# A change to a kernel

A Trainium2 kernel in raw Bass. Each change is traced through the code before it is run; then its result is given, and at the end why.

## The inputs

The reference program's inputs, by name, type and shape:

~~~text
L0_attn_x: float32 [4, 2048, 512]
L0_attn_w_qkv: float32 [1536, 512]
L0_attn_w_out: float32 [512, 512]
L0_attn_b_out: float32 [512]
L0_attn_random_features: float32 [64, 32]
L0_ffn_W_fc: float32 [2048, 512]
L0_ffn_ln_w: float32 [2048]
L0_ffn_ln_b: float32 [2048]
L0_ffn_W_proj: float32 [512, 2048]
~~~

## The kernel

This version passes the check below. Parts that the changes do not touch are left out, as marked.

~~~python
from contextlib import ExitStack
import numpy as np
import concourse.bass as bass
from concourse import mybir
F32 = mybir.dt.float32
F16 = mybir.dt.float16
BF16 = mybir.dt.bfloat16
I32 = mybir.dt.int32
ALU = mybir.AluOpType
ACT = mybir.ActivationFunctionType
AX = mybir.AxisListType
ABSMAX = bass.bass_isa.ReduceOp.max
P = 128
D = 512
KD = D // P
HEADS = 16
DH = D // HEADS
NF = 64
HID = 2048
NJ = HID // P
B, SEQ = 4, 2048
TOK = 512
SUB = TOK // P
TB = SEQ // TOK
PAIRS = HEADS // 2
SLOTS = 5
XS = 2 * KD * TOK
LN_EPS = 1e-5
VC = 65
GAMMA_EPS = 1e-6
DEN_EPS = 1e-6
X_UP = 2.0 ** 8
W_UP = 2.0 ** 8
# ... lines 34 to 36 left out
G_UP = 2.0 ** 5
# ... lines 38 to 41 left out
    for part in range(2):
# ... lines 43 to 48 left out
    pick = np.zeros((6, 2 * P), np.float32)
# ... lines 50 to 52 left out
def build_program(nc, x, w_qkv, w_out, b_out, rf, w_fc, ln_w, ln_b, w_proj, c_ident, c_sel, c_heads, c_pick, out):
# ... lines 54 to 56 left out
    with ExitStack() as ctx:
        def sb(name, shape, dt):
            return ctx.enter_context(nc.sbuf_tensor(name, shape, dt))
        def sem(name):
            return ctx.enter_context(nc.semaphore(name))
        xT = sb("xT", [P, SLOTS * XS], F16)
        wqkv = sb("wqkv", [P, 2, KD, 3 * D], F16)
        wo = sb("wo", [P, 2, KD, D], F16)
        wfc = sb("wfc", [P, KD, HID], BF16)
        wpj = sb("wpj", [P, NJ, D], BF16)
        S = sb("S", [P, TB * SUB * D], F32)
        A_bc = sb("A_bc", [P, D], F32)
        B_bc = sb("B_bc", [P, D], F32)
        bo_h = sb("bo_h", [P, D], F32)
        rfb = sb("rfb", [P, 2, 4 * NF], F16)
        nsel = sb("nsel", [P, PAIRS, P], BF16)
        heads16 = sb("heads16", [P, 2 * KD], F16)
        ident16 = sb("ident16", [P, P], F16)
        ident32 = sb("ident32", [P, P], F32)
        ones16 = sb("ones16", [P, 2], F16)
        wn = sb("wn", [P, NJ], F32)
        sc = sb("sc", [P, 16], F32)
        S_W, S_O, S_RF, S_E, S_NK, S_NS, S_CO, S_CR = range(8)
        col = lambda i: sc[:, i:i + 1]
        ARENA = 37376
        arena = sb("arena", [P, ARENA // 4], F32)
        def at(off, n, dt=F32):
            size = 4 if dt in (F32, I32) else 2
            v = arena[:, off // 4:(off + n * size) // 4]
            return v if dt == F32 else v.bitcast(dt)
        R = 0
# ... lines 88 to 96 left out
        KVQ = 16640
        qkT = at(KVQ, 2 * KD * TOK, F16).rearrange("p (a g n) -> p a g n", a=2, g=KD)
        sqL = at(KVQ + 8192, 2 * TOK).rearrange("p (a n) -> p a n", a=2)
        sqh = at(KVQ + 12288, KD * TOK, F16).rearrange("p (g n) -> p g n", g=KD)
        sql = at(KVQ + 16384, KD * TOK, F16).rearrange("p (g n) -> p g n", g=KD)
        gbuf = at(KVQ, 2 * TOK).rearrange("p (a n) -> p a n", a=2)
        accg = at(KVQ + 4096, TOK)
# ... lines 104 to 115 stand in the diff
            "p a (g n) -> p a g n", g=KD)
        yb = xat
        xhl = sb("xhl", [P, 2, 2, D], F16)
        kvs = sb("kvs", [P, PAIRS * P], F32)
        th = kvs[:, 0:D]
        kvb = sb("kvb", [P, PAIRS, P], F32)
        xres = kvb[:, :, :].rearrange("p a b -> p (a b)").rearrange("p (a n) -> p a n", a=2)
# ... lines 123 to 129 left out
        mhalf = sb("mhalf", [P, SUB], F32)
# ... lines 131 to 137 left out
        e2 = sb("e2", [P, SUB], F32)
        mm = sb("mm", [P, SUB], F32)
# ... lines 140 to 163 stand in the diff
        small = ps[2]
        proj = ps[3:5]
        feat = ps[5:7]
# ... lines 167 to 179 stand in the diff
        pe_t, t_ev = sem("pe_t"), sem("t_ev")
        p_full, p_free = sem("p_full"), sem("p_free")
        a_hi, a_sq, g_sqh, v_sql = sem("a_hi"), sem("a_sq"), sem("g_sqh"), sem("v_sql")
        pe_ssq, v_ssb, v_rt1, v_root, v_nk = sem("pe_ssq"), sem("v_ssb"), sem("v_rt1"), sem("v_root"), sem("v_nk")
        f_full, f_free, a_kp = sem("f_full"), sem("f_free"), sem("a_kp")
        pe_kv, v_kvz, v_kva = sem("pe_kv"), sem("v_kvz"), sem("v_kva")
        v_kvb0 = sem("v_kvb0")
        v_nh, v_nl, pe_nt, v_nt = sem("v_nh"), sem("v_nl"), sem("pe_nt"), sem("v_nt")
        pe_att, a_dn, v_num = sem("pe_att"), sem("a_dn"), sem("v_num")
        v_dt, v_rt, v_rr, g_mul, g_ah, v_al = (sem("v_dt"), sem("v_rt"), sem("v_rr"), sem("g_mul"), sem("g_ah"),
                                               sem("v_al"))
        pe_fc, a_g, g_free, a_gsq = sem("pe_fc"), sem("a_g"), sem("g_free"), sem("a_gsq")
        v_gh, v_gl, v_accs, g_accg = sem("v_gh"), sem("v_gl"), sem("v_accs"), sem("g_accg")
        pe_dn, a_yb, v_aph, v_apl, pe_st = sem("pe_dn"), sem("a_yb"), sem("v_aph"), sem("v_apl"), sem("pe_st")
        v_st, v_s3, v_s4, v_s5, g_rs, v_fr = (sem("v_st"), sem("v_s3"), sem("v_s4"), sem("v_s5"), sem("g_rs"),
                                              sem("v_fr"))
        v_y1, v_y, a_th, v_u, g_us, g_o = sem("v_y1"), sem("v_y"), sem("a_th"), sem("v_u"), sem("g_us"), sem("g_o")
        xr_in, o_out = sem("xr_in"), sem("o_out")
        sp_own, pe_own, a_own, g_own, v_own = sem("sp_own"), sem("pe_own"), sem("a_own"), sem("g_own"), sem("v_own")
        block = ctx.enter_context(nc.Block())
        def snap(engine, value):
            return value if isinstance(value, int) else engine.snap(value)
        def settle(engine, own):
            engine.sem_inc(own, 1)
        PU, FU = 64, 66
# ... lines 205 to 225 stand in the diff
                sp.dma_start(xln, x_v[ds(src, 1)].rearrange("a p s d -> p (a s) d")).then_inc(x_in, 16)
            def ffn_io(n):
                for s in range(SUB):
                    sp.wait_ge(g_o, 4 * n + s + 1)
                    settle(sp, sp_own)
                    sp.wait_ge(xr_in, 64 * n + 16 * s)
                    sp.dma_start(xres[:, s % 2, :], x_v[ds(n, 1), :, s, :].rearrange(
                        "a p d -> p (a d)")).then_inc(xr_in, 16)
                    if s:
                        sp.wait_ge(g_o, 4 * n + s + 2)
                        sp.dma_start(out_v[ds(n, 1), :, s - 1, :].rearrange("a p d -> p (a d)"),
                                     yb[:, s - 1, :]).then_inc(o_out, 16)
                sp.wait_ge(g_o, 4 * n + 4 + 2)
# ... lines 239 to 246 stand in the diff
                ffn_io(n0)
                if not last:
# ... lines 249 to 255 stand in the diff
            sp.wait_ge(o_out, 64 * B * TB)
        @block.tensor
# ... lines 258 to 273 stand in the diff
                for a in range(2):
                    for k in range(KD):
                        i = nc.tensor.transpose(t16[:, a * KD + k, :], xhl[:, s % 2, a, k * P:(k + 1) * P],
                                                ident16[:, :])
                i.then_inc(pe_t, 1)
# ... lines 279 to 282 left out
            def project_T(u, off, first, groups=range(KD), banks=None):
                for g in groups:
                    if banks is not None and g < 2:
                        pe.wait_ge(a_yb, banks + g + 1)
                    pe.wait_ge(p_free, u + g + 1)
                    o = proj[g % 2][:, :]
                    for i, (wa, xa) in enumerate(((0, 0), (0, 1), (1, 0))):
                        for k in range(KD):
                            c0 = first + g * P
                            ins = mm(o, wqkv[:, wa, k, c0:c0 + P], xmov(off, xa, k), i == 0 and k == 0,
                                     i == 2 and k == KD - 1)
                    ins.then_inc(p_full, 1)
            def project_v(u, off, s):
                pe.wait_ge(p_free, u + 4 + s + 1)
                o = proj[s % 2][:, :]
                for i, (wa, xa) in enumerate(((0, 0), (1, 0), (0, 1))):
                    for k in range(KD):
                        ins = mm(o, xT[:, ds(off + (xa * KD + k) * TOK + s * P, P)], wqkv[:, wa, k, 2 * D:3 * D],
                                 i == 0 and k == 0, i == 2 and k == KD - 1)
                ins.then_inc(p_full, 1)
            def square_sums(h4, r):
                pe.wait_ge(v_sql, h4 + 4 + 2)
                pe.wait_ge(v_ssb, r)
                for s in range(SUB):
                    for g in range(KD):
                        o = small[:, s * HEADS + g * 4:s * HEADS + g * 4 + 4]
                        mm(o, sqh[:, g, s * P:(s + 1) * P], heads16[:, 0:4], True, False)
                        ins = mm(o, sql[:, g, s * P:(s + 1) * P], heads16[:, 4:8], False, True)
# ... lines 311 to 399 left out
            def up(g0, off, j, i):
                pe.wait_ge(a_g, g0 + 1)
                for k in range(KD):
                    for a in range(2):
                        ins = mm(feat[i][:, :], wfc[:, k, ds(j * P, P)], xmov(off, a, k), k == 0 and a == 0,
                                 k == KD - 1 and a == 1)
                ins.then_inc(pe_fc, 1)
            def down_step(g0, n, j, i, first=False, last=False):
                pe.wait_ge(v_gl, g0 + 1 + 2)
                for s in range(SUB):
# ... lines 410 to 412 left out
                    ins = mm(down[s][:, :], gl[:, i, s * P:(s + 1) * P], wpj[:, ds(j, 1), :], False, last)
                ins.then_inc(pe_dn, 1)
            def ffn_sums(n):
                pe.wait_ge(v_apl, 2 * n + 2)
                pe.wait_ge(v_st, 2 * n)
                for s in range(SUB):
                    for q in range(2):
                        o = small[:, 2 * s + q:2 * s + q + 1]
                        mm(o, accp[:, 2 * q, s * P:(s + 1) * P], ones16[:, 0:1], True, False)
                        ins = mm(o, accp[:, 2 * q + 1, s * P:(s + 1) * P], ones16[:, 0:1], False, True)
                ins.then_inc(pe_st, 1)
            def ffn_tile(n, off, noff, first, last):
# ... lines 425 to 431 left out
                with pe.Fori(1, NJ // 2 - 1) as jj:
# ... lines 433 to 435 left out
                        down_step(g0 + j + i, n, j + i, i)
                for i in range(2):
# ... lines 438 to 448 stand in the diff
                    project_T(u, off, D, (1, 2, 3), banks=4 * n)
                    pe.wait_ge(a_yb, 4 * n + 4)
# ... lines 451 to 456 stand in the diff
                for s in (2, 3):
                    project_v(u, off, s)
                for s in range(SUB):
# ... lines 460 to 471 stand in the diff
                with pe.Fori(1, TB - 1) as t:
                    n = snap(pe, b * TB + t)
                    q_tile(b, t, n, snap(pe, b * PU + 28 + t * 8), snap(pe, b * FU + 34 + t * 8),
                           snap(pe, (n % SLOTS) * XS), snap(pe, ((n + 1) % SLOTS) * XS), False)
# ... lines 476 to 479 left out
                pe.wait_ge(f_free, FU * b + FU + 2)
# ... lines 481 to 485 left out
                pe.wait_ge(p_free, PU * b + PU + 2)
                pe.wait_ge(v_num, 32 * b + 32 + 2)
                pe.wait_ge(a_dn, 32 * b + 32 + 2)
                ffn_tile(n0, off0, snap(pe, ((n0 + 1) % SLOTS) * XS), True, False)
                with pe.Fori(1, TB - 1) as t:
                    n = snap(pe, b * TB + t)
                    ffn_tile(n, snap(pe, (n % SLOTS) * XS), snap(pe, ((n + 1) % SLOTS) * XS), False, False)
                ffn_tile_last = snap(pe, (n3 % SLOTS) * XS)
                ffn_tile(n3, ffn_tile_last, None, False, True)
                if last:
# ... lines 496 to 502 stand in the diff
        @block.scalar
# ... lines 504 to 526 stand in the diff
                act.wait_ge(p_full, u + g + 1)
                A(qkT[:, 0, g, :], proj[g % 2][:, :], ACT.Copy, scale=QK_DOWN).then_inc(a_hi, 1)
                act.wait_ge(v_sql, h4 + g + 1)
                A(sqL[:, g % 2, :], proj[g % 2][:, :], ACT.Square, scale=SQ_DOWN).then_inc(a_sq, 1)
            def exp_k(n, f, s, h):
                act.wait_ge(f_free, f + 2 * s + h + 3)
                v = kp[:, s % 2, h * D:(h + 1) * D]
                A(v, v, ACT.Exp, scale=col(S_E)).then_inc(a_kp, 1)
            def exp_q(n, f, p):
                act.wait_ge(f_full, f + p + 1)
                act.wait_ge(pe_att, 8 * n + p + 1)
                A(qp[:, p % 2, :], feat[p % 2][:, :], ACT.Exp, scale=col(S_E)).then_inc(f_free, 1)
            def denominators(n, p):
                act.wait_ge(pe_att, 8 * n + p + 1 + 2)
                if p % 2 == 0:
                    act.wait_ge(g_mul, 4 * n + p // 2 + 1)
# ... lines 543 to 557 left out
            def gelu_step(g0, i):
# ... lines 559 to 564 left out
                A(gsq[:, i, :], gbuf[:, i, :], ACT.Square).then_inc(a_gsq, 1)
            def tanh_step(e):
# ... lines 567 to 569 left out
                A(th, yb[:, ds(e % 4, 1), :].rearrange("p a d -> p (a d)"), ACT.Tanh, scale=0.5).then_inc(a_th, 1)
            def results(n, last):
                act.wait_ge(o_out, 64 * n)
                for s in ((2, 3, 0, 1) if last else range(SUB)):
                    act.wait_ge(pe_dn, 16 * n + 16 + 2)
                    A(yb[:, s, :], down[s][:, :], ACT.Copy).then_inc(a_yb, 1)
            def ffn_tile(n, prev, last):
                g0 = snap(act, 16 * n)
                with act.Fori(0, 2) as q:
                    for i in range(6):
                        gelu_step(g0 + 6 * q + 2 + i, i % 2)
                        if prev and i in (3, 5):
                            tanh_step(4 * n - 4 + 2 * q + i // 4)
# ... lines 583 to 589 stand in the diff
                    act.wait_ge(v_gl, 16 * n + 2)
                    act.wait_ge(g_accg, 16 * n + 2)
                    act.wait_ge(v_accs, 16 * n + 2)
                    act.wait_ge(a_gsq, 16 * n)
                for g in range(KD):
                    split_high(u, 32 * b + 4 * t, g, f)
                    if after_ffn and g:
                        tanh_step(4 * n - 4 + g - 1)
                    if not after_ffn and g == 2:
                        normalise(n + 1, 0)
                if after_ffn:
                    tanh_step(4 * n - 1)
# ... lines 602 to 613 stand in the diff
                with act.Fori(1, TB - 1) as t:
                    q_tile(b, t, snap(act, b * TB + t), snap(act, b * PU + 28 + t * 8), snap(act, b * FU + 34 + t * 8),
# ... lines 616 to 620 left out
                ffn_tile(n0, False, False)
                with act.Fori(1, TB - 1) as t:
                    ffn_tile(snap(act, b * TB + t), True, False)
                ffn_tile(n3, True, True)
                if last:
                    for q in range(SUB):
# ... lines 627 to 633 stand in the diff
        @block.gpsimd
# ... lines 635 to 646 stand in the diff
            def split_x(m, s):
                pool.wait_ge(pe_t, 4 * m + s + 1)
                pool.wait_ge(ln_xn, 4 * m + s + 1)
                settle(pool, g_own)
                g.tensor_scalar(xhl[:, s % 2, 0, :], xln[:, s, :], 1.0, 0.0, ALU.mult, ALU.add).then_inc(ln_hi, 1)
                pool.wait_ge(ln_hi, 4 * m + s + 1)
                g.tensor_tensor(xhl[:, s % 2, 1, :], xln[:, s, :], xhl[:, s % 2, 0, :],
                                ALU.subtract).then_inc(ln_lo, 1)
            def square_high(h4, r, gg):
# ... lines 656 to 658 left out
                g.tensor_scalar(sqh[:, gg, :], sqL[:, gg % 2, :], 1.0 / SQ_LIFT, 0.0, ALU.mult,
                                ALU.add).then_inc(g_sqh, 1)
            def attention_high(n, gg):
                pool.wait_ge(v_rr, 4 * n + gg + 1)
                pool.wait_ge(v_num, 8 * n + 2 * gg + 2 + 2)
# ... lines 664 to 695 left out
            def first_sum(n, g0):
                pool.wait_ge(a_g, g0 + 3)
                pool.wait_ge(v_apl, 2 * n)
                settle(pool, g_own)
                g.tensor_scalar(accg, gbuf[:, 0, :], 1.0, 0.0, ALU.mult, ALU.add).then_inc(g_accg, 1)
# ... lines 701 to 703 left out
            def ffn_tile(n, prev):
# ... lines 705 to 709 left out
                with pool.Fori(0, 2) as q:
                    for i in range(6):
                        sum_step(g0 + 6 * q + 2 + i, i % 2)
                        if prev and i in (3, 5):
# ... lines 714 to 723 stand in the diff
                    ffn_root(n - 1)
                    pool.wait_ge(pe_st, n)
                    settle(pool, g_own)
                for gg in range(KD):
                    square_high(h4, r, gg)
                    if after_ffn and gg:
                        finish(4 * n - 4 + gg - 1)
                if after_ffn:
# ... lines 732 to 742 stand in the diff
                q_tile(b, TB - 1, n3, False, True)
                ffn_tile(n0, False)
                with pool.Fori(1, TB) as t:
                    ffn_tile(snap(pool, b * TB + t), True)
                if last:
                    ffn_root(n3)
                    for q in range(SUB):
# ... lines 750 to 756 stand in the diff
        @block.vector
        def _(dve):
            v = nc.vector
            steps = [0]
            def then(ins):
# ... lines 762 to 835 stand in the diff
                    v.bn_stats(bst[:, s, :], xln[:, s, :]).then_inc(ln_st, 1)
                for s in range(SUB):
# ... lines 838 to 841 left out
                v.tensor_scalar(ve[:, :], mv[:, :, 1], LN_EPS, None, ALU.add).then_inc(ln_ve, 1)
            def x_scales(m):
                dve.wait_ge(ln_rstd, m + 1)
                v.tensor_scalar(xsc[:, :], rstd[:, :], X_UP, None, ALU.mult).then_inc(ln_sc, 1)
                v.scalar_tensor_tensor(xnb[:, :], mv[:, :, 0], -X_UP, rstd[:, :], ALU.mult, ALU.mult).then_inc(ln_sc, 1)
            def xT_out(m, soff, s):
# ... lines 848 to 857 stand in the diff
                                       ALU.subtract).then_inc(p_free, 1)
            def square_low(h4, g):
                dve.wait_ge(g_sqh, h4 + g + 1)
                v.scalar_tensor_tensor(sql[:, g, :], sqh[:, g, :], -SQ_LIFT, sqL[:, g % 2, :], ALU.mult,
                                       ALU.add).then_inc(v_sql, 1)
            def sums_out(r):
                dve.wait_ge(pe_ssq, r + 1)
                v.tensor_scalar(ssb[:, :], small[:, 0:SUB * HEADS], 2.0 ** -100, None, ALU.max).then_inc(v_ssb, 1)
            def roots(r):
# ... lines 867 to 869 left out
                dve.wait_ge(v_ssb, r + 1)
# ... lines 871 to 898 left out
            def add_kv(n, first):
                dve.wait_ge(pe_kv, 4 * n + 4 + 4)
                dve.wait_ge(v_kva, 2 * n)
                for j in range(2):
                    w = kvs[0:VC, j * D:(j + 1) * D]
                    if first:
                        v.tensor_copy(w, kvbank[j][0:VC, :]).then_inc(v_kva, 1)
                    else:
                        v.tensor_tensor(w, kvbank[j][0:VC, :], w, ALU.add).then_inc(v_kva, 1)
# ... lines 908 to 1038 left out
            def ffn_tile(n, prev, stats=False):
# ... lines 1040 to 1060 left out
                                silu_rows(4 * n - 4 + r, r)
                if stats:
# ... lines 1063 to 1069 stand in the diff
                h4 = 32 * b + 4 * t
                soff = snap(dve, ((n + 1) % SLOTS) * XS)
                e = 4 * n - 4
                if after_ffn:
                    split_sums(n - 1)
# ... lines 1075 to 1081 stand in the diff
                else:
                    x_stats(n + 1)
                for g in range(KD):
                    if after_ffn and g > 1:
# ... lines 1086 to 1117 left out
                v.tensor_scalar(nk[:, :], rsb[:, :], col(S_NK), None, ALU.mult).then_inc(v_nk, 1)
                v_out(n, u, 3)
                dve.wait_ge(v_nk, n + 1)
                for s in range(SUB):
# ... lines 1122 to 1133 stand in the diff
                           False, False)
                t = TB - 1
                q_tile(b, t, n3, snap(dve, b * PU + 28 + t * 8), snap(dve, b * FU + 34 + t * 8), False, True)
                attention_low(n3, 3)
                for s in range(SUB):
                    out_rows(snap(dve, b * PU + 60), 3 * SUB * D, s)
# ... lines 1140 to 1143 left out
                if last:
# ... lines 1145 to 1148 left out
                    for q in range(SUB):
                        y_rows(16 * b + 12 + q, q, n3 + 1)
# ... lines 1151 to 1157 stand in the diff
def bcast(ap, n):
    return ap.unsqueeze(len(ap.shape)).broadcast_to([*ap.shape, n])
# ... lines 1160 to 1182 left out
~~~

## The check

Each version is built for the chip and then run in the instruction-level simulator with its race detector on. The run must end, and the outputs must be finite and agree with the reference within bounds. A version can fail by a data race, a semaphore race, a deadlock, NaN or inf, wrong values, a read of memory that it has not written, or a refusal by the build. The simulator fills memory that was never written with NaN and refuses most reads of bytes that still belong to an earlier tile.

## Change 1, to the kernel above

~~~diff
--- before.py
+++ after.py
@@ -104,12 +104,6 @@
         accs = at(KVQ + 6144, TOK)
         gsq = sqL
         accp = sqh
-        stage_qkv = at(0, KD * 3 * D).rearrange("p (k n) -> p k n", k=KD)
-        stage_wo = at(24576, KD * D).rearrange("p (k n) -> p k n", k=KD)
-        neg_pj = at(0, NJ * D, BF16).rearrange("p (j n) -> p j n", j=NJ)
-        stage_fc = S[:, :].rearrange("p (k n) -> p k n", k=KD)
-        stage_pj = xT[:, XS:].bitcast(F32).rearrange("p (j n) -> p j n", j=NJ)
-        neg_fc = wpj[:, :, :].rearrange("p j n -> p (j n)").rearrange("p (k n) -> p k n", k=KD)
         xln = S[:, 0:SUB * D].rearrange("p (s n) -> p s n", s=SUB)
         xat = sb("xat", [P, SUB, D], F32)
         attT = xat[:, :, :].bitcast(F16).rearrange("p (a b) n -> p a (b n)", a=2).rearrange(
@@ -140,24 +134,29 @@
         fv = sb("fv", [P, SUB], F32)
         frs = sb("frs", [P, SUB], F32)
         fr = sb("fr", [P, SUB], F32)
+        region = [S[:, (c + 1) * SUB * D:(c + 2) * SUB * D] for c in range(3)] + [
+            xat[:, :, :].rearrange("p s n -> p (s n)")]
         mx = sb("mx", [P, 4], F32)
+        mq = sb("mq", [P, 3], F32)
         gm = sb("gm", [P, 4], F32)
         pw = sb("pw", [P, 4], F32)
         ip = sb("ip", [P, 4], F32)
-        gpart = xhl[:, 1, 0, 0:4 * NJ].bitcast(F32).rearrange("p (a n) -> p a n", a=2)
         gsum = sb("gsum", [P, 2], F32)
         thr = sb("thr", [P, 2], F32)
         nthr = sb("nthr", [P, 2], F32)
-        ones32 = xhl[:, 0, 0, 0:2 * P].bitcast(F32)
-        lnwb = yb[:, 0, 0:2 * NJ].rearrange("p (a j) -> p a j", a=2)
-        lnr = yb[:, 0, 64:64 + 4 * NJ].rearrange("p (a j) -> p a j", a=4)
-        lnp = yb[:, 0, 128:128 + 4 * NJ].bitcast(BF16)[:, 0:6 * NJ].rearrange("p (j c) -> p j c", c=6)
-        rfT = yb[:, 0, 256:256 + NF]
-        heads32 = yb[:, 0, 384:392]
-        junk = yb[:, 1:3, :]
-        ab6 = yb[0:6, 3, :]
-        pick = xhl[0:6, 1, 1, :].bitcast(F32).rearrange("p (a n) -> p a n", a=2)
-        sel32 = kvb
+        ones32 = sb("ones32", [P, P], F32)
+        flat = kvb[:, :, :].rearrange("p a b -> p (a b)")
+        ab6 = flat[0:6, 0:D]
+        pick = flat[0:6, D:D + 2 * P].rearrange("p (a n) -> p a n", a=2)
+        lnwb = flat[:, 768:768 + 2 * NJ].rearrange("p (a j) -> p a j", a=2)
+        lnr = flat[:, 800:800 + 2 * NJ].rearrange("p (a j) -> p a j", a=2)
+        lnp = flat[:, 832:832 + 3 * NJ].bitcast(BF16).rearrange("p (j c) -> p j c", c=6)
+        heads32 = flat[:, 880:880 + 2 * KD]
+        gpart = flat[:, 896:896 + 2 * NJ].rearrange("p (a n) -> p a n", a=2)
+        sel32 = at(KVQ + 16384, PAIRS * P).rearrange("p (a b) -> p a b", a=PAIRS)
+        rfT = at(R, NF)
+        ternary = (wfc[:, :, :].rearrange("p k n -> p (k n)"), wpj[:, :, :].rearrange("p j n -> p (j n)"))
+        RG = SUB * D
         ps = [ctx.enter_context(nc.psum_tensor(f"bank{i}", [P, 512], F32)) for i in range(8)]
         kvbank = ps[0:2]
         attbank = ps[0:2]
@@ -167,13 +166,13 @@
         tbank = ps[7]
         down = [ps[0], ps[1], ps[3], ps[4]]
         t16 = tbank[:, :].bitcast(F16).rearrange("p (a n) -> p a n", n=P)
-        ld_qkv, ld_wo, ld_fc, ld_pj = sem("ld_qkv"), sem("ld_wo"), sem("ld_fc"), sem("ld_pj")
-        ld_small = sem("ld_small")
+        ld = [sem(f"ld_region{c}") for c in range(4)]
+        ld_small, ld_rest = sem("ld_small"), sem("ld_rest")
         v_set = sem("v_set")
         g_const = sem("g_const")
         v_max, g_max, v_scale = sem("v_max"), sem("g_max"), sem("v_scale")
         a_gpart, v_gsum, pe_gsum, v_thr = sem("a_gpart"), sem("v_gsum"), sem("pe_gsum"), sem("v_thr")
-        a_whi, v_neg = sem("a_whi"), sem("v_neg")
+        a_whi, v_wlo, g_neg, v_tern = sem("a_whi"), sem("v_wlo"), sem("g_neg"), sem("v_tern")
         pe_ab, v_ab, pe_abc, v_abc = sem("pe_ab"), sem("v_ab"), sem("pe_abc"), sem("v_abc")
         x_in, ln_st, ln_mv, ln_ve, ln_rstd = sem("x_in"), sem("ln_st"), sem("ln_mv"), sem("ln_ve"), sem("ln_rstd")
         ln_sc, ln_xn, ln_hi, ln_lo = sem("ln_sc"), sem("ln_xn"), sem("ln_hi"), sem("ln_lo")
@@ -205,21 +204,23 @@
         ROOT_STEPS = 11
         @block.sync
         def _(sp):
-            sp.dma_start(stage_qkv, w_qkv.rearrange("(k p) n -> p k n", p=P)).then_inc(ld_qkv, 16)
-            sp.dma_start(stage_wo, w_out.rearrange("(k p) n -> p k n", p=P)).then_inc(ld_wo, 16)
-            sp.dma_start(ident32[:, :], c_ident).then_inc(ld_small, 16)
-            sp.dma_start(heads32, c_heads).then_inc(ld_small, 16)
-            sp.dma_start(sel32[:, :, :], c_sel.rearrange("p (a b) -> p a b", a=PAIRS)).then_inc(ld_small, 16)
+            for dst, src in ((ident32[:, :], c_ident), (heads32, c_heads), (lnwb[:, 0, :], ln_w),
+                             (lnwb[:, 1, :], ln_b)):
+                sp.dma_start(dst, src).then_inc(ld_small, 16)
             for h in range(4):
                 sp.dma_start(rfT[h * DH:(h + 1) * DH, :], rf).then_inc(ld_small, 16)
-            sp.dma_start(lnwb[:, 0, :], ln_w).then_inc(ld_small, 16)
-            sp.dma_start(lnwb[:, 1, :], ln_b).then_inc(ld_small, 16)
-            sp.dma_start(bo_h[:, :], b_out.rearrange("(a d) -> a d", a=1).partition_broadcast(P)).then_inc(ld_small, 16)
-            sp.dma_start(pick, c_pick.rearrange("q (a p) -> q a p", a=2)).then_inc(ld_small, 16)
-            sp.dma_start(stage_fc, w_fc.rearrange("(k p) n -> p k n", p=P)).then_inc(ld_fc, 16)
-            sp.dma_start(stage_pj, w_proj.rearrange("(j p) n -> p j n", p=P)).then_inc(ld_pj, 16)
-            sp.wait_ge(v_neg, 2)
             sp.dma_start(xln, x_v[0]).then_inc(x_in, 16)
+            for c in (1, 2, 0):
+                sp.dma_start(region[c].rearrange("p (k n) -> p k n", k=KD), w_qkv[:, c * D:(c + 1) * D].rearrange(
+                    "(k p) n -> p k n", p=P)).then_inc(ld[c], 16)
+            sp.dma_start(region[3].rearrange("p (k n) -> p k n", k=KD),
+                         w_out.rearrange("(k p) n -> p k n", p=P)).then_inc(ld[3], 16)
+            sp.dma_start(sel32, c_sel.rearrange("p (a b) -> p a b", a=PAIRS)).then_inc(ld_rest, 16)
+            sp.dma_start(bo_h[:, :], b_out.rearrange("(a d) -> a d", a=1).partition_broadcast(P)).then_inc(ld_rest, 16)
+            sp.dma_start(pick, c_pick.rearrange("q (a p) -> q a p", a=2)).then_inc(ld_rest, 16)
+            for i, c in enumerate((1, 2, 0, 3)):
+                sp.wait_ge(v_wlo, i + 1)
+                sp.dma_start(region[c], w_fc[c * P:(c + 1) * P, :]).then_inc(ld[c], 16)
             def load_x(m):
                 src = snap(sp, m % (B * TB))
                 sp.wait_ge(ln_lo, 4 * m)
@@ -239,8 +240,6 @@
                 sp.dma_start(out_v[ds(n, 1), :, SUB - 1, :].rearrange("a p d -> p (a d)"),
                              yb[:, SUB - 1, :]).then_inc(o_out, 16)
             def row(b, last):
-                with sp.Fori(1, TB) as t:
-                    load_x(snap(sp, b * TB + t + 1))
                 sp.wait_ge(pe_att, 32 * b + 32 + 2)
                 settle(sp, sp_own)
                 n0 = snap(sp, b * TB)
@@ -249,7 +248,17 @@
                     load_x(snap(sp, n0 + TB + 1))
                 with sp.Fori(1, TB) as t:
                     ffn_io(snap(sp, b * TB + t))
-            load_x(1)
+                if not last:
+                    with sp.Fori(1, TB) as t:
+                        load_x(snap(sp, n0 + TB + t + 1))
+            for t in range(TB):
+                load_x(t + 1)
+                if t == 1:
+                    for c in range(4):
+                        sp.wait_ge(v_tern, c + 1)
+                        sp.dma_start(region[c].rearrange("p (j n) -> p j n", j=4), w_proj[4 * c * P:4 * (c + 1) * P, :]
+                                     .rearrange("(j p) n -> p j n", p=P)).then_inc(ld[c], 16)
+            sp.wait_ge(v_abc, 2)
             with sp.Fori(0, B - 1) as b:
                 row(b, False)
             row(B - 1, True)
@@ -258,16 +267,20 @@
         def _(pe):
             def mm(o, lhsT, rhs, start, stop, **kw):
                 return nc.tensor.matmul(o, lhsT, rhs, start=start, stop=stop, skip_group_check=True, **kw)
-            pe.wait_ge(g_const, 1)
-            pe.wait_ge(v_gsum, 2)
-            mm(small[:, 0:2], ones32, gsum[:, :], True, True).then_inc(pe_gsum, 1)
-            pe.wait_ge(v_neg, 4)
-            for j in range(NJ):
-                i = mm(feat[1][0:6, :], lnp[:, j, :], wpj[:, j, :], j == 0, j == NJ - 1)
-            i.then_inc(pe_ab, 1)
-            pe.wait_ge(v_ab, 1)
-            for h in range(2):
-                mm(proj[h][:, :], pick[:, h, :], ab6, True, True).then_inc(pe_abc, 1)
+            def weight_mean(q):
+                pe.wait_ge(g_const, 1)
+                pe.wait_ge(v_gsum, q + 1)
+                mm(small[:, 80 + q:81 + q], ones32[:, :], gsum[:, q:q + 1], True, True).then_inc(pe_gsum, 1)
+            def layer_norm_rows():
+                pe.wait_ge(v_tern, 8)
+                pe.wait_ge(v_ssb, TB)
+                for j in range(NJ):
+                    i = mm(small[0:6, :], lnp[:, j, :], wpj[:, j, :], j == 0, j == NJ - 1)
+                i.then_inc(pe_ab, 1)
+                for h in range(2):
+                    pe.wait_ge(v_ab if h == 0 else v_abc, 1)
+                    mm(small[:, :], pick[:, h, :], ab6, True, True).then_inc(pe_abc, 1)
+                pe.wait_ge(v_abc, 2)
             def transpose_x(m, s):
                 pe.wait_ge(ln_lo, 4 * m + s + 1)
                 pe.wait_ge(t_ev, 4 * m + s)
@@ -438,11 +451,13 @@
                     if not last:
                         up(g0 + NJ + i, noff, i, i)
                     down_step(g0 + NJ - 2 + i, n, NJ - 2 + i, i, last=i == 1)
-            def kv_tile(b, t, n, after_ffn=False):
+            def kv_tile(b, t, n, after_ffn=False, setup=None):
                 u = snap(pe, b * PU + t * 8)
                 f = snap(pe, b * FU + t * 8)
                 off = snap(pe, (n % SLOTS) * XS)
                 pe.wait_ge(t_ev, 4 * n + 4)
+                if setup == 0:
+                    pe.wait_ge(v_wlo, 1)
                 if after_ffn:
                     project_T(u, off, D, (0,), banks=4 * n)
                     ffn_sums(n - 1)
@@ -451,6 +466,8 @@
                     pe.wait_ge(v_st, 2 * n)
                 else:
                     project_T(u, off, D)
+                if setup == 0:
+                    pe.wait_ge(v_wlo, 2)
                 for s in range(2):
                     project_v(u, off, s)
                 square_sums(32 * b + 4 * t, 8 * b + t)
@@ -460,12 +477,12 @@
                     for h in range(2):
                         k_features(f, s, h)
                     transpose_x(n + 1, s)
+                    if setup in (0, 2) and s == SUB - 1:
+                        weight_mean(setup // 2)
                     if s:
                         kv_sums(n, u, s - 1)
                 kv_sums(n, u, SUB - 1)
             def row(b, last):
-                with pe.Fori(1, TB) as t:
-                    kv_tile(b, t, snap(pe, b * TB + t))
                 n0 = snap(pe, b * TB)
                 q_tile(b, 0, n0, snap(pe, b * PU + 32), snap(pe, b * FU + 34), snap(pe, (n0 % SLOTS) * XS),
                        snap(pe, ((n0 + 1) % SLOTS) * XS), True)
@@ -496,7 +513,11 @@
                     ffn_sums(n3)
                 else:
                     kv_tile(snap(pe, b + 1), 0, snap(pe, n0 + TB), after_ffn=True)
-            kv_tile(0, 0, 0)
+                    with pe.Fori(1, TB) as t:
+                        kv_tile(snap(pe, b + 1), t, snap(pe, n0 + TB + t))
+            for t in range(TB):
+                kv_tile(0, t, t, setup=t)
+            layer_norm_rows()
             with pe.Fori(0, B - 1) as b:
                 row(b, False)
             row(B - 1, True)
@@ -504,23 +525,22 @@
         def _(act):
             def A(o, i, f, **kw):
                 return nc.scalar.activation(o, i, f, **kw)
-            act.wait_ge(v_scale, 1)
-            A(wqkv[:, 0, :, :], stage_qkv, ACT.Copy, scale=col(S_W)).then_inc(a_whi, 1)
-            A(wo[:, 0, :, :], stage_wo, ACT.Copy, scale=col(S_O)).then_inc(a_whi, 1)
-            for q, (stage, l) in enumerate(((stage_fc, ld_fc), (stage_pj, ld_pj))):
-                act.wait_ge(l, 16)
-                flat = stage.rearrange("p a n -> p (a n)")
-                for c in range(NJ):
-                    if NJ * q + c >= 2:
-                        act.wait_ge(a_gpart, NJ * q + c - 1)
-                    A(junk[:, c % 2, :], flat[:, c * D:(c + 1) * D], ACT.Abs,
-                      accum_out=gpart[:, q, c:c + 1]).then_inc(a_gpart, 1)
             def normalise(m, s):
                 act.wait_ge(ln_sc, 2 * m + 2)
                 A(xln[:, s, :], xln[:, s, :], ACT.Identity, scale=xsc[:, s:s + 1],
                   bias=xnb[:, s:s + 1]).then_inc(ln_xn, 1)
+            def weight_sums(q, c):
+                act.wait_ge(ld[c], 16 * (2 + q))
+                for i in range(4):
+                    j = 4 * c + i
+                    A(ternary[q][:, j * D:(j + 1) * D], region[c][:, i * D:(i + 1) * D], ACT.Abs,
+                      accum_out=gpart[:, q, j:j + 1]).then_inc(a_gpart, 1)
             for s in range(SUB):
                 normalise(0, s)
+            act.wait_ge(v_scale, 1)
+            for c in (1, 2, 0, 3):
+                w, k = (wqkv[:, 0, :, c * D:(c + 1) * D], S_W) if c < 3 else (wo[:, 0, :, :], S_O)
+                A(w, region[c].rearrange("p (k n) -> p k n", k=KD), ACT.Copy, scale=col(k)).then_inc(a_whi, 1)
             def split_high(u, h4, g, fwait=None):
                 if fwait is not None and g == 0:
                     act.wait_ge(f_full, fwait)
@@ -583,7 +603,7 @@
                 for i in range(2 if last else 4):
                     gelu_step(g0 + NJ - 2 + i, i % 2)
                 results(n, last)
-            def kv_tile(b, t, n, after_ffn=False):
+            def kv_tile(b, t, n, after_ffn=False, setup=None):
                 u = snap(act, b * PU + t * 8)
                 f = snap(act, b * FU + t * 8)
                 if after_ffn:
@@ -602,12 +622,15 @@
                     normalise(n + 1, 0)
                 for s in range(1, SUB):
                     normalise(n + 1, s)
+                if setup in (0, 2):
+                    weight_sums(setup // 2, 0)
+                    weight_sums(setup // 2, 1)
                 for s in range(SUB):
                     for h in range(2):
                         exp_k(n, f, s, h)
+                    if setup in (0, 2) and s < 2:
+                        weight_sums(setup // 2, 2 + s)
             def row(b, last):
-                with act.Fori(1, TB) as t:
-                    kv_tile(b, t, snap(act, b * TB + t))
                 n0 = snap(act, b * TB)
                 n3 = snap(act, b * TB + TB - 1)
                 q_tile(b, 0, n0, snap(act, b * PU + 32), snap(act, b * FU + 34), True, False)
@@ -627,7 +650,10 @@
                         tanh_step(16 * b + 12 + q)
                 else:
                     kv_tile(snap(act, b + 1), 0, snap(act, n0 + TB), after_ffn=True)
-            kv_tile(0, 0, 0)
+                    with act.Fori(1, TB) as t:
+                        kv_tile(snap(act, b + 1), t, snap(act, n0 + TB + t))
+            for t in range(TB):
+                kv_tile(0, t, t, setup=t)
             with act.Fori(0, B - 1) as b:
                 row(b, False)
             row(B - 1, True)
@@ -635,12 +661,10 @@
         def _(pool):
             g = nc.gpsimd
             g.memset(mhalf[:, :], -0.5)
-            g.memset(ones32, 1.0)
+            g.memset(ones32[:, :], 1.0)
             g.memset(rfb[:, :, :], 0.0)
             g.memset(nrm[:, :, :], 0.0)
             g.memset(ones16[:, :], 1.0).then_inc(g_const, 1)
-            pool.wait_ge(v_max, 4)
-            g.partition_all_reduce(gm[:, :], mx[:, :], P, ABSMAX).then_inc(g_max, 1)
             def rsqrt_x(m):
                 pool.wait_ge(ln_ve, m + 1)
                 g.tensor_tensor(rstd[:, :], ve[:, :], mhalf[:, :], ALU.pow).then_inc(ln_rstd, 1)
@@ -714,10 +738,13 @@
                             finish(4 * n - 4 + 2 * q + i // 4)
                 for i in range(2):
                     sum_step(g0 + NJ - 2 + i, i)
+            pool.wait_ge(g_const, 1)
             rsqrt_x(0)
             for s in range(SUB):
                 split_x(0, s)
-            def kv_tile(b, t, n, after_ffn=False):
+            pool.wait_ge(v_max, 6)
+            g.partition_all_reduce(gm[:, :], mx[:, :], P, ABSMAX).then_inc(g_max, 1)
+            def kv_tile(b, t, n, after_ffn=False, setup=None):
                 h4, r = 32 * b + 4 * t, 8 * b + t
                 rsqrt_x(n + 1)
                 if after_ffn:
@@ -732,11 +759,15 @@
                     finish(4 * n - 1)
                 for s in range(SUB):
                     split_x(n + 1, s)
+                if setup in (0, 2):
+                    q = setup // 2
+                    pool.wait_ge(v_thr, q + 1)
+                    for c in range(4):
+                        g.tensor_scalar(ternary[q][:, c * RG:(c + 1) * RG], region[c], nthr[:, q:q + 1], None,
+                                        ALU.is_lt).then_inc(g_neg, 1)
             def row(b, last):
                 n0 = snap(pool, b * TB)
                 n3 = snap(pool, b * TB + TB - 1)
-                with pool.Fori(1, TB) as t:
-                    kv_tile(b, t, snap(pool, b * TB + t))
                 q_tile(b, 0, n0, True, False)
                 with pool.Fori(1, TB - 1) as t:
                     q_tile(b, t, snap(pool, b * TB + t), False, False)
@@ -750,7 +781,11 @@
                         finish(16 * b + 12 + q)
                 else:
                     kv_tile(snap(pool, b + 1), 0, snap(pool, n0 + TB), after_ffn=True)
-            kv_tile(0, 0, 0)
+                    with pool.Fori(1, TB) as t:
+                        kv_tile(snap(pool, b + 1), t, snap(pool, n0 + TB + t))
+            for t in range(TB):
+                kv_tile(0, t, t, setup=t)
+            pool.wait_ge(v_tern, 8)
             with pool.Fori(0, B - 1) as b:
                 row(b, False)
             row(B - 1, True)
@@ -762,74 +797,22 @@
                 steps[0] += 1
                 ins.then_inc(v_set, 1)
                 dve.wait_ge(v_set, steps[0])
-            for s_, k_ in ((p_free, 2), (f_free, 2), (v_sql, 2), (pe_kv, 4), (pe_att, 2), (v_num, 2), (a_dn, 2),
-                           (g_mul, 2), (a_g, 2), (v_gl, 2), (g_accg, 2), (v_accs, 2), (a_yb, 4), (pe_t, 2),
-                           (pe_dn, 2), (g_o, 2)):
-                dve.sem_inc(s_, k_)
-            v.memset(mx[:, :], 0.0)
-            dve.wait_ge(ld_small, 16 * 11)
-            v.tensor_copy(ident16[:, :], ident32[:, :])
-            then(v.tensor_copy(heads16[:, :], heads32))
-            v.tensor_reduce(mx[:, 2:3], rfT, AX.X, ALU.max, apply_absolute_value=True).then_inc(v_max, 1)
-            v.tensor_reduce(mx[:, 3:4], lnwb[:, 0, :], AX.X, ALU.max, apply_absolute_value=True).then_inc(v_max, 1)
-            dve.wait_ge(ld_qkv, 16)
-            v.tensor_reduce(mx[:, 0:1], stage_qkv.rearrange("p k n -> p (k n)"), AX.X, ALU.max,
-                            apply_absolute_value=True).then_inc(v_max, 1)
-            dve.wait_ge(ld_wo, 16)
-            v.tensor_reduce(mx[:, 1:2], stage_wo.rearrange("p k n -> p (k n)"), AX.X, ALU.max,
-                            apply_absolute_value=True).then_inc(v_max, 1)
-            dve.wait_ge(g_max, 1)
-            then(v.tensor_scalar(pw[:, :].bitcast(I32), gm[:, :].bitcast(I32), 0x7F800000, None, ALU.bitwise_and))
-            then(v.tensor_scalar(pw[:, :], pw[:, :], 2.0 ** -100, None, ALU.max))
-            then(v.reciprocal(ip[:, :], pw[:, :]))
-            v.tensor_scalar(col(S_W), ip[:, 0:1], W_UP, None, ALU.mult)
-            v.tensor_scalar(col(S_O), ip[:, 1:2], W_UP, None, ALU.mult)
-            v.tensor_scalar(col(S_RF), ip[:, 2:3], W_UP, None, ALU.mult)
-            v.scalar_tensor_tensor(col(S_E), pw[:, 0:1], 2.0 ** -16, pw[:, 2:3], ALU.mult, ALU.mult)
-            v.tensor_scalar(col(S_NK), ip[:, 2:3], 2.0 ** 19, None, ALU.mult)
-            v.tensor_scalar(col(S_NS), ip[:, 2:3], -(2.0 ** 13), None, ALU.mult)
-            v.scalar_tensor_tensor(col(S_CO), pw[:, 0:1], 2.0 ** -14, pw[:, 1:2], ALU.mult, ALU.mult)
-            v.tensor_scalar(col(S_CR), pw[:, 3:4], 1.0 / G_UP, None, ALU.mult)
-            then(v.tensor_scalar(wn[:, :], lnwb[:, 0, :], ip[:, 3:4], G_UP, ALU.mult, ALU.mult))
-            v.tensor_scalar(nsel[:, :, :], sel32[:, :, :], col(S_NS), None, ALU.mult)
-            v.tensor_scalar(bo_h[:, :], bo_h[:, :], 0.5, None, ALU.mult).then_inc(v_scale, 1)
-            then(v.tensor_copy(lnr[:, 0, :], wn[:, :]))
-            then(v.tensor_copy(lnr[:, 1, :], lnwb[:, 1, :]))
-            for part in range(3):
-                for q in range(2):
-                    then(v.tensor_copy(lnp[:, :, 3 * q + part], lnr[:, q, :]))
-                    if part < 2:
-                        then(v.tensor_tensor(lnr[:, q, :], lnr[:, q, :], lnp[:, :, 3 * q + part], ALU.subtract))
-            for h in range(4):
-                r = slice(h * DH, (h + 1) * DH)
-                ins = v.tensor_scalar(rfb[r, 0, h * NF:(h + 1) * NF], rfT[r, :], sc[r, S_RF:S_RF + 1], None, ALU.mult)
-            then(ins)
-            for h in range(4):
-                r = slice(h * DH, (h + 1) * DH)
-                v.scalar_tensor_tensor(rfb[r, 1, h * NF:(h + 1) * NF], rfT[r, :], sc[r, S_RF:S_RF + 1],
-                                       rfb[r, 0, h * NF:(h + 1) * NF], ALU.mult, ALU.subtract)
-            for i, (w, stage, c) in enumerate(((wqkv, stage_qkv, S_W), (wo, stage_wo, S_O))):
-                dve.wait_ge(a_whi, i + 1)
-                then(v.scalar_tensor_tensor(w[:, 1, :, :].rearrange("p k n -> p (k n)"),
-                                            stage.rearrange("p k n -> p (k n)"), col(c),
-                                            w[:, 0, :, :].rearrange("p k n -> p (k n)"), ALU.mult, ALU.subtract))
-            for q in range(2):
-                dve.wait_ge(a_gpart, NJ * (q + 1))
-                v.tensor_reduce(gsum[:, q:q + 1], gpart[:, q, :], AX.X, ALU.add).then_inc(v_gsum, 1)
-            dve.wait_ge(pe_gsum, 1)
-            then(v.tensor_scalar(thr[:, :], small[:, 0:2], 1.0 / (HID * D), GAMMA_EPS, ALU.mult, ALU.add))
-            then(v.tensor_scalar(nthr[:, :], thr[:, :], -0.5, None, ALU.mult))
-            then(v.tensor_scalar(thr[:, :], thr[:, :], 0.5, None, ALU.mult))
-            for q, (stage, neg, w) in enumerate(((stage_fc, neg_fc, wfc), (stage_pj, neg_pj, wpj))):
-                v.tensor_scalar(neg, stage, nthr[:, q:q + 1], None, ALU.is_lt).then_inc(v_neg, 1)
-                dve.wait_ge(v_neg, 2 * q + 1)
-                v.scalar_tensor_tensor(w[:, :, :], stage, thr[:, q:q + 1], neg, ALU.is_gt,
-                                       ALU.subtract).then_inc(v_neg, 1)
-            dve.wait_ge(pe_ab, 1)
-            v.tensor_copy(ab6, feat[1][0:6, :]).then_inc(v_ab, 1)
-            for h, dst in enumerate((A_bc, B_bc)):
-                dve.wait_ge(pe_abc, h + 1)
-                v.tensor_copy(dst[:, :], proj[h][:, :]).then_inc(v_abc, 1)
+            def threshold(q):
+                dve.wait_ge(pe_gsum, q + 1)
+                t, nt = thr[:, q:q + 1], nthr[:, q:q + 1]
+                then(v.tensor_scalar(t, small[:, 80 + q:81 + q], 1.0 / (HID * D), GAMMA_EPS, ALU.mult, ALU.add))
+                then(v.tensor_scalar(t, t, 0.5, None, ALU.mult))
+                v.tensor_scalar(nt, t, -1.0, None, ALU.mult).then_inc(v_thr, 1)
+            def make_ternary(q, c):
+                dve.wait_ge(g_neg, 4 * q + c + 1)
+                w = ternary[q][:, c * RG:(c + 1) * RG]
+                v.scalar_tensor_tensor(w, region[c], thr[:, q:q + 1], w, ALU.is_gt, ALU.subtract).then_inc(v_tern, 1)
+            def layer_norm_rows():
+                dve.wait_ge(pe_ab, 1)
+                v.tensor_copy(ab6, small[0:6, :]).then_inc(v_ab, 1)
+                for h, dst in enumerate((A_bc, B_bc)):
+                    dve.wait_ge(pe_abc, h + 1)
+                    v.tensor_copy(dst[:, :], small[:, :]).then_inc(v_abc, 1)
             def x_stats(m):
                 dve.wait_ge(x_in, 16 * m + 16)
                 for s in range(SUB):
@@ -848,10 +831,67 @@
                 dve.wait_ge(pe_t, 4 * m + s + 1 + 2)
                 dst = xT[:, ds(soff, XS)].rearrange("p (a n) -> p a n", n=TOK)[:, :, s * P:(s + 1) * P]
                 v.tensor_scalar(dst, t16, 1.0, None, ALU.mult).then_inc(t_ev, 1)
+            for s_, k_ in ((p_free, 2), (f_free, 2), (v_sql, 2), (pe_kv, 4), (pe_att, 2), (v_num, 2), (a_dn, 2),
+                           (g_mul, 2), (a_g, 2), (v_gl, 2), (g_accg, 2), (v_accs, 2), (a_yb, 4), (pe_t, 2),
+                           (pe_dn, 2), (g_o, 2)):
+                dve.sem_inc(s_, k_)
+            dve.wait_ge(ld_small, 16 * 8)
+            v.tensor_copy(ident16[:, :], ident32[:, :])
+            then(v.tensor_copy(heads16[:, :], heads32))
             x_stats(0)
-            x_scales(0)
+            v.tensor_reduce(mx[:, 2:3], rfT, AX.X, ALU.max, apply_absolute_value=True).then_inc(v_max, 1)
+            v.tensor_reduce(mx[:, 3:4], lnwb[:, 0, :], AX.X, ALU.max, apply_absolute_value=True).then_inc(v_max, 1)
+            for i, c in enumerate((1, 2, 0, 3)):
+                dve.wait_ge(ld[c], 16)
+                dst = mq[:, i:i + 1] if c < 3 else mx[:, 1:2]
+                ins = v.tensor_reduce(dst, region[c], AX.X, ALU.max, apply_absolute_value=True)
+                if i == 0:
+                    ins.then_inc(v_max, 1)
+                    x_scales(0)
+                elif i < 3:
+                    then(ins)
+                else:
+                    ins.then_inc(v_max, 1)
+            dve.wait_ge(v_max, 4)
+            v.tensor_reduce(mx[:, 0:1], mq[:, :], AX.X, ALU.max).then_inc(v_max, 2)
             for s in range(SUB):
                 xT_out(0, 0, s)
+            dve.wait_ge(g_max, 1)
+            then(v.tensor_scalar(pw[:, :].bitcast(I32), gm[:, :].bitcast(I32), 0x7F800000, None, ALU.bitwise_and))
+            then(v.tensor_scalar(pw[:, :], pw[:, :], 2.0 ** -100, None, ALU.max))
+            then(v.reciprocal(ip[:, :], pw[:, :]))
+            v.tensor_scalar(col(S_W), ip[:, 0:1], W_UP, None, ALU.mult)
+            v.tensor_scalar(col(S_O), ip[:, 1:2], W_UP, None, ALU.mult)
+            v.tensor_scalar(col(S_RF), ip[:, 2:3], W_UP, None, ALU.mult)
+            v.scalar_tensor_tensor(col(S_E), pw[:, 0:1], 2.0 ** -16, pw[:, 2:3], ALU.mult, ALU.mult)
+            v.tensor_scalar(col(S_NK), ip[:, 2:3], 2.0 ** 19, None, ALU.mult)
+            v.tensor_scalar(col(S_NS), ip[:, 2:3], -(2.0 ** 13), None, ALU.mult)
+            v.scalar_tensor_tensor(col(S_CO), pw[:, 0:1], 2.0 ** -14, pw[:, 1:2], ALU.mult, ALU.mult)
+            v.tensor_scalar(col(S_CR), pw[:, 3:4], 1.0 / G_UP, None, ALU.mult)
+            then(v.tensor_scalar(wn[:, :], lnwb[:, 0, :], ip[:, 3:4], G_UP, ALU.mult, ALU.mult))
+            dve.wait_ge(ld_rest, 48)
+            v.tensor_scalar(nsel[:, :, :], sel32[:, :, :], col(S_NS), None, ALU.mult)
+            v.tensor_scalar(bo_h[:, :], bo_h[:, :], 0.5, None, ALU.mult).then_inc(v_scale, 1)
+            for h in range(4):
+                r = slice(h * DH, (h + 1) * DH)
+                ins = v.tensor_scalar(rfb[r, 0, h * NF:(h + 1) * NF], rfT[r, :], sc[r, S_RF:S_RF + 1], None, ALU.mult)
+            then(ins)
+            for h in range(4):
+                r = slice(h * DH, (h + 1) * DH)
+                v.scalar_tensor_tensor(rfb[r, 1, h * NF:(h + 1) * NF], rfT[r, :], sc[r, S_RF:S_RF + 1],
+                                       rfb[r, 0, h * NF:(h + 1) * NF], ALU.mult, ALU.subtract)
+            for i, c in enumerate((1, 2, 0, 3)):
+                dve.wait_ge(a_whi, i + 1)
+                w, k = (wqkv[:, :, :, c * D:(c + 1) * D], S_W) if c < 3 else (wo[:, :, :, :], S_O)
+                v.scalar_tensor_tensor(w[:, 1, :, :], region[c].rearrange("p (k n) -> p k n", k=KD), col(k),
+                                       w[:, 0, :, :], ALU.mult, ALU.subtract).then_inc(v_wlo, 1)
+            then(v.tensor_copy(lnr[:, 0, :], wn[:, :]))
+            then(v.tensor_copy(lnr[:, 1, :], lnwb[:, 1, :]))
+            for part in range(3):
+                for q in range(2):
+                    then(v.tensor_copy(lnp[:, :, 3 * q + part], lnr[:, q, :]))
+                    if part < 2:
+                        then(v.tensor_tensor(lnr[:, q, :], lnr[:, q, :], lnp[:, :, 3 * q + part], ALU.subtract))
             def split_low(u, h4, g):
                 dve.wait_ge(a_sq, h4 + g + 1)
                 v.scalar_tensor_tensor(qkT[:, 1, g, :], proj[g % 2][:, :], QK_DOWN, qkT[:, 0, g, :], ALU.mult,
@@ -1063,7 +1103,7 @@
                     x_stats(n + 2)
                 for i in range(2):
                     ffn_step(g0 + NJ - 2 + i, NJ - 2 + i, i)
-            def kv_tile(b, t, n, after_ffn=False):
+            def kv_tile(b, t, n, after_ffn=False, setup=None):
                 u = snap(dve, b * PU + t * 8)
                 f = snap(dve, b * FU + t * 8)
                 r = 8 * b + t
@@ -1075,7 +1115,7 @@
                     dve.wait_ge(v_apl, 2 * n)
                     dve.wait_ge(pe_dn, 16 * n + 2)
                     settle(dve, v_own)
-                if isinstance(t, int):
+                if isinstance(t, int) and t == 0:
                     v.memset(vv[:, :, :, 2 * DH], 1.0)
                 if after_ffn:
                     x_scales(n + 1)
@@ -1122,12 +1162,18 @@
                     for h in range(2):
                         k_minus_norm(n, f, s, h)
                     xT_out(n + 1, soff, s)
-                add_kv(n, isinstance(t, int))
+                    if setup in (0, 2) and s == 2:
+                        q = setup // 2
+                        dve.wait_ge(a_gpart, NJ * (q + 1))
+                        v.tensor_reduce(gsum[:, q:q + 1], gpart[:, q, :], AX.X, ALU.add).then_inc(v_gsum, 1)
+                    if setup in (1, 3):
+                        make_ternary(setup // 2, s)
+                if setup in (0, 2):
+                    threshold(setup // 2)
+                add_kv(n, isinstance(t, int) and t == 0)
             def row(b, last):
                 n0 = snap(dve, b * TB)
                 n3 = snap(dve, b * TB + TB - 1)
-                with dve.Fori(1, TB) as t:
-                    kv_tile(b, t, snap(dve, b * TB + t))
                 q_tile(b, 0, n0, snap(dve, b * PU + 32), snap(dve, b * FU + 34), True, False)
                 with dve.Fori(1, TB - 1) as t:
                     q_tile(b, t, snap(dve, b * TB + t), snap(dve, b * PU + 28 + t * 8), snap(dve, b * FU + 34 + t * 8),
@@ -1151,7 +1197,11 @@
                         silu_rows(16 * b + 12 + q, q)
                 else:
                     kv_tile(snap(dve, b + 1), 0, snap(dve, n0 + TB), after_ffn=True)
-            kv_tile(0, 0, 0)
+                    with dve.Fori(1, TB) as t:
+                        kv_tile(snap(dve, b + 1), t, snap(dve, n0 + TB + t))
+            for t in range(TB):
+                kv_tile(0, t, t, setup=t)
+            layer_norm_rows()
             with dve.Fori(0, B - 1) as b:
                 row(b, False)
             row(B - 1, True)
~~~

### Trace

1. The diff, in order.
 - Views: the old stages go. `region[0..2]` = S columns 2048..8191, `region[3]` = xat. `mq` and `ones32` are new tensors. The small constants move into `flat` (kvb), `sel32` to arena KVQ+16384, `rfT` to arena 0. `ternary` is wfc and wpj.
 - Semaphores: `ld[0..3]`, `ld_rest`, `v_wlo`, `g_neg`, `v_tern` replace five others.
 - SP: new load order, and regions are reloaded with w_fc and then w_proj. Later kv loads move to the end of `row`.
 - PE: `weight_mean` in small[:,80+q] and `layer_norm_rows` in small.
 - Act: `weight_sums`. Pool: the `is_lt` pass and a later all-reduce. DVE: setup is rewritten, with `threshold`, `make_ternary` and `t == 0` tests.
 - PE, Act, Pool and DVE: batch 0 runs `kv_tile(0, t, t, setup=t)`, and later batches run t = 1..3 after the FFN.

2. Layout. `flat` has 1024 words: ab6 0..511, pick 512..767, lnwb 768..799, lnr 800..831, lnp 832..879 (96 bf16 = 16*6), heads32 880..887, gpart 896..927. All are disjoint. sel32 ends at 33024+4096 = 37120, under 37376. Growth is 12+512 bytes; hidden tensors prevent a total.

3. Do loads and counts agree? ld_small gets 4+4 = 8 DMAs, and the wait is `16 * 8`. ld_rest gets 3, and the wait is 48. x_in gets 16 from the first load, and `load_x(1)` follows ln_lo 4. v_max goes 1 (rfT), 2 (lnwb), 3 (c=1), 4 (c=3), then +2 = 6; Pool waits for 6. All four mx columns are written, so the removed memset leaves no gap. `mq` entries 1 and 2 are awaited by `then`, and entry 0 by v_max 4.

4. Can startup deadlock? DVE does x_stats(0), reduces c=1, then x_scales(0), which needs ln_rstd 1. Pool gives that before any v_max wait. Act normalises before waiting for v_scale. Pool split_x(0,3) needs pe_t 4, which is 2 preset plus two transposes; transpose 1 needs t_ev 1 from `xT_out(0, 0, 0)`. DVE issues xT_out before waiting for g_max, so Pool reaches the all-reduce. PE's first transposes are in omitted lines, but the old gates before them are gone and nothing printed holds them. The preset `sem_inc` calls precede x_stats(0), and Pool's pe_t wait follows ln_ve, so no ambiguous increment is met.

5. Are the rearranged weights ready? Act copies c in the order 1,2,0,3 after v_scale, which follows DVE's four ld waits. DVE waits for a_whi i+1 before each low part. PE waits for v_wlo 1 before K columns D..2D-1, and for v_wlo 2 before V. rfb, nsel and sc are written earlier on DVE than v_wlo 1. Q columns and wo are covered by the later v_tern 8 wait. Pool's rfb zeroing precedes its own g_const wait, then g_max, then DVE's rfb writes. Closed.

6. Region reuse. SP waits for v_wlo 1..4 and reloads c=1,2,0,3. The DVE instruction behind each value reads that region after Act's read. ld[c] goes to 32. `w_fc[c*P:(c+1)*P, :]` is [128,2048], matching wfc k=c. Then w_proj rows 512c.. form four 512-wide blocks, matching wpj j=4c..4c+3, and ld[c] reaches 48. Act waits for `16 * (2 + q)` = 32, then 48. The w_proj reload waits for v_tern c+1, whose DVE instruction waited for g_neg c+1, and Act's sum was covered by a_gpart 16.

7. Does the sum chain stall in tile 0? Act sums c=0,1 before the exponentials, c=2 after s=0 and c=3 after s=1. DVE waits for a_gpart 16 at s=2, after k_minus_norm(2), so Act has what exp_k(1) needs. PE reaches weight_mean at s=3 after its features and transpose; t_ev from xT_out at s=2 was issued before the DVE wait. DVE threshold comes after the s loop, and Pool's `v_thr` wait comes after all four split_x. No cycle. Tile 2 repeats this with a_gpart 32, v_gsum 2, pe_gsum 2 and v_thr 2.

8. SP against the tiles: load_x(1) needs ln_lo 4, given by Pool before tile 0, and load_x(2) needs 8, given by Pool in tile 0. The v_tern 1..4 waits are met in DVE tile 1, whose x tile 2 is already loaded. Tile 2 needs x tile 3, issued after v_tern 4. load_x(4) needs ln_lo 16, from tile 2. Tile 3 makes v_tern 5..8. Closed.

9. Bank small: could PE write it while DVE reads? weight_mean follows v_gsum 1, after sums_out(0). The threshold read is followed by square_sums(1), which waits for v_sql values produced by DVE after that read. The Trainium skill's PSUM page says a first matmul clears the bank's bits and not its data; the 64 sums are already read. Tile 2 is the same. layer_norm_rows waits for v_ssb 4 and v_tern 8; the two broadcasts wait for v_ab 1 and v_abc 1. So the bank alternates PE, DVE, PE.

10. Ternary arithmetic: Abs output lands in wfc/wpj as scratch and Pool overwrites it after v_thr. DVE then computes (x > t) - w in place, same index to same index. `t` is awaited twice by `then`. The Pool op has SBUF operands only, with a [P,1] scalar. The Vector page of the Trainium skill warns that same-engine read-after-write needs a wait; lnr, lnp, ip, sc, rfb and thr each have one.

11. Loop indices. Batch 0 uses integer t = 0..3, so the old `isinstance(t, int)` would have reset kvs each time; `and t == 0` closes that, and the vv memset likewise. In rows, `kv_tile(snap(b+1), t, n0+TB+t)` gives the old values: row 0 handles n = 5..7, and SP loads 5, then 6..8; row 2 ends at load 16. Order on each engine is as before.

12. Entering row 0: Pool could write attention into xat, region[3], but `pool.wait_ge(v_tern, 8)` closes it. SP could write xres over lnp, pick and ab6, but v_abc 2 closes it. DVE reaches row after its own pe_abc waits. The kvb zeroing line (`v_kvb0`) is omitted; if it stood inside the first kv tiles it would hit gpart or lnp. No printed line puts it there.

13. Weighing: no printed access lacks an ordering wait, and no wait lacks its increments. The riskiest new accesses are the region reloads, closed by v_wlo and v_tern, and threshold in small, closed by v_sql. Remaining doubt is the omitted kvb lines and the SBUF total. The forecast is a pass.

Verdict before the run: it passes the check (chance of passing: 82 in 100).

### Result

The version passed the check.

## Why change 1 passed

A near version failed with a data race:

~~~text
RaceCondition: Single-core race (core 0)
READ(mhalf) without proper synchronization with prior op WRITE(mhalf) which is Pool instruction #5, but this READ is only synchronized with Pool instructions through #4.
Prior Instruction I-8318 :  PL Memset out=[dt.float32@mhalf_set:[[4, 128], [1, 4]]] mode=Const constant=3204448256 
Current Instruction I-8324 :  PL TensorTensor wait:S[ln_ve]>=1 out=[dt.float32@rstd_set:[[4, 128], [1, 4]]] in=[dt.float32@ve_set:[[4, 128], [1, 4]], dt.float32@mhalf_set:[[4, 128], [1, 4]]] op=AluOpType.pow  update:S[ln_rstd]++1
~~~

From that version to this one:

~~~diff
--- before.py
+++ after.py
@@ -739,4 +739,5 @@
                 for i in range(2):
                     sum_step(g0 + NJ - 2 + i, i)
+            pool.wait_ge(g_const, 1)
             rsqrt_x(0)
             for s in range(SUB):
~~~

The place where this most easily breaks is Pool's start. `g.memset(mhalf[:, :], -0.5)` is followed by `rsqrt_x(0)`, which reads `mhalf` in `g.tensor_tensor(rstd[:, :], ve[:, :], mhalf[:, :], ALU.pow)`. Its own wait, `pool.wait_ge(ln_ve, m + 1)`, orders DVE's `ve`, and here not Pool's write of `mhalf`.

In the earlier kernel the order came indirectly. PE waited for `g_const` and posted `pe_gsum`, DVE waited for `pe_gsum` before `x_stats(0)`, and `ln_ve` carried that to Pool. The change moves `x_stats(0)` ahead of that chain. Pool's `pool.wait_ge(v_max, 4)` and all-reduce also move behind the first split.

`pool.wait_ge(g_const, 1)` restores the order, because `g_const` is posted by the last memset. The near version lacks exactly this line. Its message names WRITE(mhalf) as Pool instruction #5 and a read synchronized only through #4, with `ln_ve` as its only wait.

The deciding rule comes from the message: program order on Pool does not order a write before a later read. The Trainium skill's GPSIMD page warns of this for partitions that a different core wrote. Here both operands cover the same 128 partitions, so each core reads its own writes, and that page does not show harm for this pair. The near version on a chip: not run.

The trace in hindsight. The forecast was right. No step addresses `mhalf`: step 5 uses the `g_const` wait only for the zeroing of `rfb`, and step 10 applies the same-engine rule only to DVE tensors. Step 13 instead ranks the region reloads and `small` as riskiest, so the decisive line was seen without its main purpose. Steps 4, 9 and 12 rest partly on left-out lines: the first transposes, the call of `sums_out`, and the `kvb` zeroing. The pass settles for the simulator the doubt over `kvb`, and the build in it settles the SBUF total.

To carry over. When setup work is moved earlier or a wait is moved behind it, list for each constant written by a Pool memset which semaphore path reaches its first Pool read, including paths that ran through other engines.
